# A change to a kernel

A Trainium2 kernel in raw Bass. Each change is traced through the code before it is run; then its result is given, and at the end why.

## The inputs

From the reference program:

~~~python
kernel_name = 'mk_gnn_preln_d2_gnn_r32_8e1ee1'
~~~

The reference program's inputs, by name, type and shape:

~~~text
x: float32 [256, 512]
src: int32 [4096]
dst: int32 [4096]
edge_attr_20: float32 [4096, 20]
edge_attr_4: float32 [4096, 4]
edge_weight: float32 [4096]
L0_gnn_weight: float32 [512, 512]
L0_gnn_bias: float32 [512]
L1_gnn_w_in2f_s: float32 [128, 32]
L1_gnn_w_in2f_v: float32 [128, 32]
L1_gnn_W1: float32 [20, 32]
L1_gnn_b1: float32 [32]
L1_gnn_W2: float32 [32, 192]
L1_gnn_b2: float32 [192]
L1_gnn_w_f2o1_s: float32 [64, 128]
L1_gnn_w_f2o1_v: float32 [64, 128]
L1_gnn_w_f2o2_s: float32 [128, 128]
L1_gnn_w_f2o2_v: float32 [128, 128]
~~~

## The kernel

This version passes the check below. Parts that the changes do not touch are left out, as marked.

~~~python
from contextlib import ExitStack
import math
import concourse.bass as bass
from concourse import mybir
P = 128
F32 = mybir.dt.float32
F32R = mybir.dt.float32r
BF16 = mybir.dt.bfloat16
I32 = mybir.dt.int32
ALU = mybir.AluOpType
ACT = mybir.ActivationFunctionType
NODES = 256
FEAT = 512
EDGES = 4096
B = FEAT // 4
F = 32
RADIAL = 20
NCH = NODES // P
KCH = FEAT // P
GROUPS = 4
CHUNKS = EDGES // (GROUPS * P)
TILES = GROUPS * CHUNKS
GLEN = EDGES // GROUPS
LN_EPS = 1e-5
H_SCALE = 1.0 / math.sqrt(B) / math.sqrt(2 * F)
IS3 = 1.0 / math.sqrt(3.0)
OUT_SCALE = 1.0 / math.sqrt(B)
# ... lines 28 to 34 stand in the diff
        def sem(name):
            return ctx.enter_context(nc.semaphore(name))
        bank = [ctx.enter_context(nc.psum_tensor(f"bank{i}", [P, 512], F32)) for i in range(8)]
        count_ps = [bank[0][:, 0:NODES], bank[1][:, 0:NODES]]
        h0t_ps = [bank[2][:], bank[3][:]]
        y_ps = [bank[4][:], bank[5][:]]
        z_ps = [bank[6][:], bank[7][:]]
        adj_ps = [bank[2][:, 0:NODES], bank[3][:, 0:NODES]]
        conv_ps = [bank[0][:], bank[1][:]]
        h1t_ps = [bank[2][:], bank[3][:]]
        h_ps = bank[4][:, 0:NCH * P]
        fil_ps = [bank[6][:], bank[7][:]]
        gath_ps = [bank[2][:], bank[3][:]]
        agg_ps = [bank[0][:, 0:NODES], bank[1][:, 0:NODES]]
# ... lines 49 to 54 stand in the diff
        ident = ident_wide[:, P:2 * P]
# ... lines 56 to 72 stand in the diff
        DT = sb("DT", [P, NCH, EDGES], BF16)
        stats = sb("stats", [P, NCH, 6])
# ... lines 75 to 95 stand in the diff
        z_abs = sb("z_abs", [P, GLEN])
# ... lines 97 to 117 stand in the diff
        t_abs, t_exp, t_ln, t_pos = (z_pos[:, i * NODES:(i + 1) * NODES] for i in range(4))
        os1 = sb("os1", [P, NODES])
# ... lines 120 to 145 stand in the diff
        block = ctx.enter_context(nc.Block())
        @block.sync
# ... lines 148 to 169 stand in the diff
                           allow_small_or_imprecise_dtypes=True).then_inc(iota_ready, 1)
            nc.gpsimd.memset(ident_wide[:], 0.0).then_inc(ident0, 1)
            pool.wait_ge(ident0, 1)
            nc.gpsimd.affine_select(out=ident_wide[:], in_=ident_wide[:], compare_op=ALU.not_equal, fill=1.0,
                                    base=P, pattern=[[-1, 3 * P]], channel_multiplier=1).then_inc(ident_ready, 1)
            nc.gpsimd.iota(node_id[:], [[P, NCH]], base=0, channel_multiplier=1,
                           allow_small_or_imprecise_dtypes=True).then_inc(iota_ready, 1)
            pool.wait_ge(ident_ready, 1)
# ... lines 178 to 199 stand in the diff
                nc.gpsimd.tensor_tensor(hid[:, cols], z_abs[:, cols], z_pos[:, cols], ALU.add).then_inc(hid_ready, 1)
            pool.wait_ge(in_bias, 16)
            pool.wait_ge(in_x, 16)
            pool.wait_ge(stats_done, NCH)
# ... lines 204 to 211 stand in the diff
            act.wait_ge(negmean_ready, 1)
            for c in range(NCH):
# ... lines 214 to 220 stand in the diff
            for n in range(2):
                cols = slice(512 * n, 512 * n + 512)
                act.wait_ge(z_done, n + 1)
                nc.scalar.activation(z_abs[:, cols], z_ps[n], ACT.Abs, bias=b1).then_inc(z_abs_ready, 1)
                nc.scalar.activation(z_pos[:, cols], z_ps[n], ACT.Relu, bias=b1).then_inc(z_free, 1)
                act.wait_ge(z_abs_ready, n + 1)
                nc.scalar.activation(z_abs[:, cols], z_abs[:, cols], ACT.Exp, scale=-1.0).then_inc(z_exp_ready, 1)
# ... lines 228 to 255 stand in the diff
                nc.scalar.copy(M_hi[:, k % 2], M[:, k % 2]).then_inc(mhi_ready, 1)
            act.wait_ge(scat_done, CHUNKS)
            nc.scalar.copy(agg_sb[:, 0], agg_ps[0]).then_inc(agg_ready, 1)
            act.wait_ge(os1_done, 1)
            nc.scalar.activation(t_abs, os1_ps, ACT.Abs).then_inc(t_abs_ready, 1)
            act.wait_ge(t_abs_ready, 1)
            nc.scalar.activation(t_exp, t_abs, ACT.Exp, scale=-1.0).then_inc(t_exp_ready, 1)
            act.wait_ge(t_exp_ready, 1)
            nc.scalar.activation(t_ln, t_exp, ACT.Ln, bias=half[:], scale=0.5).then_inc(t_ln_ready, 1)
        @block.vector
# ... lines 266 to 272 stand in the diff
            dve.wait_ge(stats_done, NCH)
            for c in range(NCH):
# ... lines 275 to 289 stand in the diff
            dve.wait_ge(adjsum_done, 1)
            dve.wait_ge(ident_ready, 1)
            for c in range(NCH):
                nc.vector.scalar_tensor_tensor(out=adj[:, c], in0=adj_ps[c], scalar=1.0,
                                               in1=ident_wide[:, P - P * c:3 * P - P * c], op0=ALU.min, op1=ALU.add,
                                               accum_out=degs[:, c:c + 1]).then_inc(adj_ready, 1)
# ... lines 296 to 344 stand in the diff
            dve.wait_ge(h_done, 2)
            for c in range(NCH):
                nc.vector.tensor_scalar(H[:, c], h_ps[:, c * P:(c + 1) * P], rstd1[:, c:c + 1], H_SCALE, ALU.mult,
                                        ALU.mult).then_inc(H_ready, 1)
# ... lines 349 to 351 left out
            nc.vector.tensor_tensor(H_rest[:], H[:], H_part[:, 0], ALU.subtract).then_inc(H_rest_ready, 1)
            dve.wait_ge(H_rest_ready, 1)
# ... lines 354 to 374 stand in the diff
                gath = gath_ps[b].rearrange("p (t c f) -> p t c f", t=GROUPS, c=4)
                dve.wait_ge(gath_done, k + 1)
# ... lines 377 to 382 stand in the diff
                nc.vector.tensor_tensor(M[:, b, :, 3:8:2], gath[:, :, 1:4],
                                        QW[:, ts, 0:1, F:2 * F].to_broadcast([P, GROUPS, 3, F]),
                                        ALU.mult).then_inc(m_ready, 1)
                dve.wait_ge(dot_step, 2 * k + 1)
                nc.vector.tensor_tensor(dot2, dot3[:, :, 0], dot3[:, :, 1], ALU.add).then_inc(dot_step, 1)
                dve.wait_ge(dot_step, 2 * k + 2)
                nc.vector.tensor_tensor(M[:, b, :, 1], dot2, dot3[:, :, 2], ALU.add).then_inc(m_ready, 1)
            def low_parts(k):
                b = k % 2
                dve.wait_ge(mhi_ready, k + 1)
                if k >= 2:
                    dve.wait_ge(scat_done, k - 1)
# ... lines 395 to 401 stand in the diff
            dve.wait_ge(scat_done, CHUNKS)
            nc.vector.tensor_copy(agg_sb[:, 1], agg_ps[1]).then_inc(agg_ready, 1)
            dve.wait_ge(t_abs_ready, 1)
            nc.vector.tensor_scalar(t_pos, os1_ps, 0.0, None, ALU.max).then_inc(t_pos_ready, 1)
            dve.wait_ge(t_pos_ready, 1)
            dve.wait_ge(t_ln_ready, 1)
            nc.vector.tensor_tensor(os1[:], t_ln, t_pos, ALU.add).then_inc(os1_ready, 1)
            for c in range(NCH):
# ... lines 410 to 448 stand in the diff
                nc.tensor.matmul(adj_ps[c], ident_b[:], count_b[:, c], start=True, stop=False)
                for j in range(NCH):
                    last = nc.tensor.matmul(adj_ps[c][:, j * P:(j + 1) * P], count_b[:, j, c * P:(c + 1) * P],
# ... lines 452 to 477 stand in the diff
                pe.wait_ge(h1_ready, c + 1)
                for n in range(4):
# ... lines 480 to 487 stand in the diff
                                            h1t[:, c, n * P:(n + 1) * P], w, start=True, stop=True)
                last.then_inc(h_done, 1)
            def gather(k):
# ... lines 491 to 498 stand in the diff
                    t = k * GROUPS + g
                    for n in range(3 * NCH):
                        c, part = n % NCH, n // NCH
                        last = nc.tensor.matmul(gath_ps[k % 2][:, g * P:(g + 1) * P], DT[:, c, t * P:(t + 1) * P],
                                                H_part[:, part, c], start=n == 0, stop=n == 3 * NCH - 1)
                last.then_inc(gath_done, 1)
            def scatter(k):
                pe.wait_ge(mhi_ready, k + 1)
                pe.wait_ge(sr_ready, k + 1)
                for part in (M_hi, M_lo):
                    if part is M_lo:
                        pe.wait_ge(mlo_ready, k + 1)
                    for g in range(GROUPS):
                        t = k * GROUPS + g
                        for half_ in range(2):
                            rows = part[:, k % 2, g, 4 * half_:4 * half_ + 4].rearrange("p m f -> p (m f)")
                            last = nc.tensor.matmul(agg_ps[half_], rows, S_r[:, t],
                                                    start=t == 0 and part is M_hi,
# ... lines 517 to 529 stand in the diff
            pe.wait_ge(o2s_ready, 1)
            for c in range(NCH):
# ... lines 532 to 543 stand in the diff
        a = np.asarray(a)
        a = a.reshape((GROUPS, CHUNKS, P) + a.shape[1:])
        a = np.moveaxis(a, (2, 1, 0), (0, 1, 2))
        return np.ascontiguousarray(a.reshape((P, TILES) + a.shape[3:]))
    src, dst = np.asarray(i["src"]), np.asarray(i["dst"])
    w1 = np.asarray(i["L1_gnn_W1"])
    w1_diag = np.zeros((GROUPS * RADIAL, P), w1.dtype)
    for g in range(GROUPS):
# ... lines 552 to 557 stand in the diff
    pack[:, W_IN_V:W_IN_V + F] = i["L1_gnn_w_in2f_v"]
    pack[:, W_O1VT:W_O1VT + P] = np.tile(np.asarray(i["L1_gnn_w_f2o1_v"]).T, (1, 2))
    pack[:, W_O2V:W_O2V + P] = i["L1_gnn_w_f2o2_v"]
    pack[:, W_O2S:W_O2S + P] = i["L1_gnn_w_f2o2_s"]
    pack[0:2 * F, W_O1S:W_O1S + P] = i["L1_gnn_w_f2o1_s"]
    pack[:, W_B1] = np.tile(np.asarray(i["L1_gnn_b1"]), GROUPS)
    return {
        "x": np.asarray(i["x"]),
        "idx": np.concatenate([tiles(src), tiles(dst)], axis=1),
        "dst_row": dst.reshape(GROUPS, CHUNKS, P).transpose(1, 0, 2).reshape(1, EDGES),
# ... lines 568 to 574 stand in the diff
        "gcn_b": np.asarray(i["L0_gnn_bias"]).reshape(1, FEAT),
    }
def kernel(**inputs):
    import numpy as np
# ... lines 579 to 591 left out
~~~

## The check

Each version is built for the chip and then run in the instruction-level simulator with its race detector on. The run must end, and the outputs must be finite and agree with the reference within bounds. A version can fail by a data race, a semaphore race, a deadlock, NaN or inf, wrong values, a read of memory that it has not written, or a refusal by the build. The simulator fills memory that was never written with NaN and refuses most reads of bytes that still belong to an earlier tile. The race detector takes semaphore waits and drains, with what follows from them, as order. Queue order serves between TensorE's matmuls and transposes, except in the row-tile case below; on another engine it does not order a compute instruction's write after an earlier compute instruction's read, whatever the distance. It also counts as data races, when nothing orders them, two engines on one PSUM bank and 32-partition quadrant, reads included; two matmuls from different row tiles of one tiling mode into one bank and quadrant; and two Pool instructions in which different Q7 cores both read or both write the same 16 partitions, the cores being counted from each operand's start partition. A wait on an engine's compute instruction covers its earlier compute instructions. Most reads of SBUF or PSUM bytes last written under another tensor's name are refused, padding included.

## Change 1, to the kernel above

~~~diff
--- before.py
+++ after.py
@@ -28,7 +28,7 @@
 W_IN_S, W_IN_V, W_O1VT, W_O2V, W_O2S, W_O1S, W_B1 = 0, 32, 64, 192, 320, 448, 576
 W_PACK = 577
 FIL_ORDER = (0, 3, 2, 1)
-def gnn_kernel(nc, x, idx, dst_row, edge_cols, radial, w1_diag, w2_rep, b2_row, w_pack, gcn_w, gcn_b, out):
+def gnn_kernel(nc, x, idx, dst_row, edge_cols, radial, w1_diag, w2_diag, b2_row, w_pack, gcn_w, gcn_b, out):
     with ExitStack() as ctx:
         def sb(name, shape, dt=F32):
             return ctx.enter_context(nc.sbuf_tensor(name, shape, dt))
@@ -49,6 +49,7 @@
         wvv_ps = bank[5][:, 0:P]
         os1_ps = bank[4][:, 0:NODES]
         fin_ps = [bank[6][:], bank[7][:]]
+        os2_ps = bank[5][:, 0:NODES]
         iota_b = sb("iota_b", [P, NODES], BF16)
         node_id = sb("node_id", [P, NCH])
         ident_wide = sb("ident_wide", [P, 3 * P])
@@ -56,17 +57,15 @@
         ident_b = sb("ident_b", [P, P], BF16)
         ones3 = sb("ones3", [3, P], BF16)
         idx_i = sb("idx_i", [P, 2 * TILES], I32)
-        idx_f = sb("idx_f", [P, 2 * TILES])
-        dst_low = sb("dst_low", [P, EDGES // 2], I32)
+        idx_b = sb("idx_b", [P, 2 * TILES, 2], BF16)
         edge_sb = sb("edge_sb", [P, 5 * TILES])
         w1_sb = sb("w1_sb", [GROUPS * RADIAL, P])
-        w2_sb = sb("w2_sb", [P, 4 * F])
         b2_sb = sb("b2_sb", [3, 4 * F])
         wp = sb("wp", [P, W_PACK])
-        gw = sb("gw", [P, KCH, FEAT])
+        gw_hi = sb("gw_hi", [P, KCH, FEAT], F32R)
+        gw_lo = sb("gw_lo", [P, KCH, FEAT], F32R)
         bias_sb = sb("bias_sb", [P, FEAT])
         x_sb = sb("x_sb", [P, NCH, FEAT])
-        dst_high = gw[:].rearrange("p k n -> p (k n)").bitcast(I32)
         S = sb("S", [P, TILES, NODES], BF16)
         D = sb("D", [P, TILES, NODES], BF16)
         S_r = sb("S_r", [P, TILES, NODES], F32R)
@@ -75,21 +74,25 @@
         mv = sb("mv", [P, NCH, 2])
         negmean = sb("negmean", [P, NCH])
         h0 = sb("h0", [P, NCH, FEAT])
-        h0t = sb("h0t", [P, NCH, FEAT])
+        h0t_hi = sb("h0t_hi", [P, NCH, FEAT], F32R)
+        h0t_lo = sb("h0t_lo", [P, NCH, FEAT], F32R)
         count_b = sb("count_b", [P, NCH, NODES], BF16)
-        adj = sb("adj", [P, NCH, NODES])
+        adj = sb("adj", [P, NCH, NODES], F32R)
         degs = sb("degs", [P, 2 * NCH])
         roots = sb("roots", [P, 2 * NCH])
         rsq = sb("rsq", [P, 2 * NCH])
-        y_s = sb("y_s", [P, NCH, FEAT])
+        y_hi = sb("y_hi", [P, NCH, FEAT], F32R)
+        y_lo = sb("y_lo", [P, NCH, FEAT], F32R)
         x1 = sb("x1", [P, NCH, FEAT])
         stats1 = sb("stats1", [P, NCH, 6])
         mv1 = sb("mv1", [P, NCH, 2])
-        negmean1 = sb("negmean1", [P, NCH])
+        sum1 = sb("sum1", [P, NCH])
+        mean1 = sb("mean1", [P, NCH])
         var1 = sb("var1", [P, NCH])
         std1 = sb("std1", [P, NCH])
         rstd1 = sb("rstd1", [P, NCH])
-        h1, h1t = h0, h0t
+        h1 = h0
+        h1t = sb("h1t", [P, NCH, FEAT])
         H = sb("H", [P, NCH, P])
         H_rest = sb("H_rest", [P, NCH, P])
         H_part = sb("H_part", [P, 3, NCH, P], BF16)
@@ -97,21 +100,26 @@
         radial_sb = z_abs[0:GROUPS * RADIAL]
         z_pos = sb("z_pos", [P, GLEN])
         hid = sb("hid", [P, GLEN])
-        w2_diag = sb("w2_diag", [P, GROUPS * 4 * F])
-        b2_s = sb("b2_s", [3, 4 * F])
-        b2_rest = sb("b2_rest", [3, 2, 4 * F])
+        w2_sb = sb("w2_sb", [P, GROUPS * 4 * F])
+        b2_rest = sb("b2_rest", [3, 4 * F])
         b2_part = sb("b2_part", [3, 3, 4 * F], BF16)
-        b2_acc = sb("b2_acc", [3, 2, 4 * F])
+        b2_row_part = sb("b2_row_part", [3, 3, 4 * F], BF16)
+        b2_sum = sb("b2_sum", [3, 4 * F])
         b2_sel = sb("b2_sel", [3, GROUPS, 4 * F], BF16)
         q = sb("q", [P, TILES, 4])
         QW = sb("QW", [P, TILES, 4, 2 * F])
+        fil_sb = sb("fil_sb", [P, 2, 512])
+        early = QW[:].rearrange("p t c f -> p (t c f)")
+        gw = early[:, 0:2048].rearrange("p (k n) -> p k n", k=KCH)
+        dst_b = early[:, 2048:4096].bitcast(BF16)
+        dst_all = early[:, 4096:8192].bitcast(I32)
         free = D[:].rearrange("p t n -> p (t n)").bitcast(F32)
         M = free[:, 0:2048].rearrange("p (b t m f) -> p b t m f", b=2, t=GROUPS, m=8)
         dot3 = free[:, 2048:2432].rearrange("p (t c f) -> p t c f", t=GROUPS, c=3)
         dot2 = free[:, 2432:2560].rearrange("p (t f) -> p t f", t=GROUPS)
         out_sb = free[:, 2560:3584].rearrange("p (c f) -> p c f", c=NCH)
-        M_hi = sb("M_hi", [P, 2, GROUPS, 8, F], F32R)
-        M_lo = sb("M_lo", [P, 2, GROUPS, 8, F], F32R)
+        M_hi, M_lo = (part[:].rearrange("p k n -> p (k n)").rearrange("p (b t m f) -> p b t m f", b=2, t=GROUPS, m=8)
+                      for part in (gw_hi, gw_lo))
         wvv = sb("wvv", [P, 3, P])
         o2s = sb("o2s", [P, P])
         agg_sb = sb("agg_sb", [P, 2, NODES])
@@ -120,26 +128,27 @@
         half = sb("half", [P, 1])
         half_ready = sem("half_ready")
         in_idx, in_x, in_edge, in_radial, in_w1 = map(sem, ("in_idx", "in_x", "in_edge", "in_radial", "in_w1"))
-        in_gw, in_pack, in_w2, in_b2, in_bias, in_dst = map(sem, ("in_gw", "in_pack", "in_w2", "in_b2", "in_bias", "in_dst"))
-        out_done, in_dst_high = sem("out_done"), sem("in_dst_high")
+        in_gw, in_gw2, in_pack, in_w2, in_b2, in_bias, in_dst = map(sem, ("in_gw", "in_gw2", "in_pack", "in_w2", "in_b2", "in_bias", "in_dst"))
+        out_done = sem("out_done")
         iota_ready, ident0, ident_ready, identb_ready = map(sem, ("iota_ready", "ident0", "ident_ready", "identb_ready"))
-        idxf_ready, onehots_ready, dt_ready, sr_ready = map(sem, ("idxf_ready", "onehots_ready", "dt_ready", "sr_ready"))
+        idxb_ready, onehots_ready, dt_ready, sr_ready = map(sem, ("idxb_ready", "onehots_ready", "dt_ready", "sr_ready"))
         stats_done, mv_done, negmean_ready, h0_ready = map(sem, ("stats_done", "mv_done", "negmean_ready", "h0_ready"))
-        h0t_done, h0t_ready, y_done, counts_done = map(sem, ("h0t_done", "h0t_ready", "y_done", "counts_done"))
+        h0t_done, h0t_ready, h0t_lo_ready, gw_hi_ready, gw_lo_ready, y_done, counts_done = map(sem, ("h0t_done", "h0t_ready", "h0t_lo_ready", "gw_hi_ready", "gw_lo_ready", "y_done", "counts_done"))
         count_ready, adjsum_done, adj_ready, degs_ready = map(sem, ("count_ready", "adjsum_done", "adj_ready", "degs_ready"))
-        roots_ready, rsq_ready, ys_ready, conv_done = map(sem, ("roots_ready", "rsq_ready", "ys_ready", "conv_done"))
+        roots_ready, rsq_ready, yhi_ready, ylo_ready, conv_done = map(sem, ("roots_ready", "rsq_ready", "yhi_ready", "ylo_ready", "conv_done"))
         xb_ready, x1_ready, stats1_done, mv1_done = map(sem, ("xb_ready", "x1_ready", "stats1_done", "mv1_done"))
-        negmean1_ready, var1_ready, std1_ready, rstd1_ready = map(sem, ("negmean1_ready", "var1_ready", "std1_ready", "rstd1_ready"))
-        h1_ready, h1t_done, h1t_ready, h_done = map(sem, ("h1_ready", "h1t_done", "h1t_ready", "h_done"))
+        var1_ready, std1_ready, rstd1_ready = map(sem, ("var1_ready", "std1_ready", "rstd1_ready"))
+        h1_ready, h1t_done, h_done = map(sem, ("h1_ready", "h1t_done", "h_done"))
+        h1t_ready = [sem(f"h1t{c}_ready") for c in range(NCH)]
         H_ready, H_rest_ready, H_part_ready = map(sem, ("H_ready", "H_rest_ready", "H_part_ready"))
         z_done, z_abs_ready, z_exp_ready, z_ln_ready, z_free = map(sem, ("z_done", "z_abs_ready", "z_exp_ready", "z_ln_ready", "z_free"))
-        hid_ready, w2_zeroed, w2_ready, b2_step, b2_ready = map(sem, ("hid_ready", "w2_zeroed", "w2_ready", "b2_step", "b2_ready"))
+        hid_ready, b2_step, b2_ready, dstb_ready, filsb_ready, sum1_ready, o1s_ready = map(sem, ("hid_ready", "b2_step", "b2_ready", "dstb_ready", "filsb_ready", "sum1_ready", "o1s_ready"))
         q_ready, fil_done, qw_ready = map(sem, ("q_ready", "fil_done", "qw_ready"))
         gath_done, gath_used, dot_step, m_ready, mhi_ready, mlo_ready, scat_done = map(
             sem, ("gath_done", "gath_used", "dot_step", "m_ready", "mhi_ready", "mlo_ready", "scat_done"))
         wvv_zeroed, wvv_done, wvv_ready, o2s_ready, agg_ready, os1_done = map(sem, ("wvv_zeroed", "wvv_done", "wvv_ready", "o2s_ready", "agg_ready", "os1_done"))
-        t_abs_ready, t_exp_ready, t_ln_ready, t_pos_ready, os1_ready, fin_done, out_ready = map(
-            sem, ("t_abs_ready", "t_exp_ready", "t_ln_ready", "t_pos_ready", "os1_ready", "fin_done", "out_ready"))
+        t_abs_ready, t_exp_ready, t_ln_ready, t_pos_ready, os1_ready, fin_done, os2_done, out_ready = map(
+            sem, ("t_abs_ready", "t_exp_ready", "t_ln_ready", "t_pos_ready", "os1_ready", "fin_done", "os2_done", "out_ready"))
         x_v = x.rearrange("(c p) f -> p c f", p=P)
         out_v = out.rearrange("(c p) f -> p c f", p=P)
         gw_v = gcn_w.rearrange("(k p) n -> p k n", p=P)
@@ -148,22 +157,22 @@
         def _(sp):
             sp.dma_start(idx_i[:], idx).then_inc(in_idx, 16)
             sp.dma_start(x_sb[:], x_v).then_inc(in_x, 16)
-            sp.dma_start(gw[:, 0:2], gw_v[:, 0:2]).then_inc(in_gw, 16)
-            sp.dma_start(gw[:, 2:4], gw_v[:, 2:4]).then_inc(in_gw, 16)
             sp.dma_start(w1_sb[:], w1_diag).then_inc(in_w1, 16)
             sp.dma_start(radial_sb, radial).then_inc(in_radial, 16)
+            sp.dma_start(gw[:, 0:2], gw_v[:, 0:2]).then_inc(in_gw, 16)
+            sp.dma_start(gw[:, 2:4], gw_v[:, 2:4]).then_inc(in_gw2, 16)
             sp.dma_start(wp[:], w_pack).then_inc(in_pack, 16)
             sp.dma_start(edge_sb[:], edge_cols).then_inc(in_edge, 16)
-            sp.dma_start(w2_sb[:], w2_rep).then_inc(in_w2, 16)
             sp.dma_start(b2_sb[:], b2_row.to_broadcast([3, 4 * F])).then_inc(in_b2, 16)
+            sp.dma_start(dst_all, dst_row.to_broadcast([P, EDGES])).then_inc(in_dst, 16)
+            sp.dma_start(w2_sb[:], w2_diag).then_inc(in_w2, 16)
             sp.dma_start(bias_sb[:], gcn_b.to_broadcast([P, FEAT])).then_inc(in_bias, 16)
-            sp.dma_start(dst_low[:], dst_row[:, 0:EDGES // 2].to_broadcast([P, EDGES // 2])).then_inc(in_dst, 16)
-            sp.wait_ge(y_done, NCH)
-            sp.dma_start(dst_high, dst_row[:, EDGES // 2:EDGES].to_broadcast([P, EDGES // 2])).then_inc(in_dst_high, 16)
             for c in range(NCH):
                 sp.wait_ge(out_ready, c + 1)
-                sp.dma_start(out_v[:, c], out_sb[:, c]).then_inc(out_done, 16)
-            sp.wait_ge(out_done, 16 * NCH)
+                sp.dma_start(out_v[:, c, B:FEAT], out_sb[:, c, B:FEAT]).then_inc(out_done, 16)
+            sp.wait_ge(out_ready, NCH + 1)
+            sp.dma_start(out_v[:, :, 0:B], out_sb[:, :, 0:B]).then_inc(out_done, 16)
+            sp.wait_ge(out_done, 16 * (NCH + 1))
         @block.gpsimd
         def _(pool):
             nc.gpsimd.iota(iota_b[:], [[1, NODES]], base=0, channel_multiplier=0,
@@ -178,22 +187,10 @@
             nc.gpsimd.tensor_copy(ident_b[:], ident).then_inc(identb_ready, 1)
             nc.gpsimd.memset(ones3[:], 1.0).then_inc(b2_ready, 1)
             nc.gpsimd.memset(wvv[:], 0.0).then_inc(wvv_zeroed, 1)
-            nc.gpsimd.memset(w2_diag[:], 0.0).then_inc(w2_zeroed, 1)
-            pool.wait_ge(w2_zeroed, 1)
-            pool.wait_ge(in_w2, 16)
-            for g in range(GROUPS):
-                rows = slice(F * g, F * g + F)
-                col = g * 4 * F
-                if g >= 1:
-                    pool.wait_ge(w2_ready, 2 * g)
-                nc.gpsimd.tensor_copy(w2_diag[rows, col:col + 3 * F], w2_sb[rows, 0:3 * F]).then_inc(w2_ready, 1)
-                nc.gpsimd.tensor_scalar(w2_diag[rows, col + 3 * F:col + 4 * F], w2_sb[rows, 3 * F:4 * F], IS3, None,
-                                        ALU.mult).then_inc(w2_ready, 1)
-            pool.wait_ge(w2_ready, 2 * GROUPS)
-            pool.wait_ge(in_edge, 16)
-            nc.gpsimd.tensor_tensor(q[:], edge_sb[:, 0:4 * TILES].rearrange("p (t c) -> p t c", c=4),
-                                    edge_sb[:, 4 * TILES:5 * TILES, None].to_broadcast([P, TILES, 4]),
-                                    ALU.mult).then_inc(q_ready, 1)
+            for n, ready in enumerate((in_gw, in_gw2)):
+                pool.wait_ge(gw_hi_ready, n + 1)
+                nc.gpsimd.tensor_tensor(gw_lo[:, 2 * n:2 * n + 2], gw[:, 2 * n:2 * n + 2],
+                                        gw_hi[:, 2 * n:2 * n + 2].bitcast(F32), ALU.subtract).then_inc(gw_lo_ready, 1)
             for n in range(2):
                 cols = slice(512 * n, 512 * n + 512)
                 pool.wait_ge(z_ln_ready, n + 1)
@@ -204,8 +201,48 @@
             pool.wait_ge(h0_ready, NCH)
             nc.gpsimd.tensor_tensor(x_sb[:], x_sb[:], bias_sb[:, None, :].to_broadcast([P, NCH, FEAT]),
                                     ALU.add).then_inc(xb_ready, 1)
+            pool.wait_ge(in_edge, 16)
+            nc.gpsimd.tensor_tensor(q[:], edge_sb[:, 0:4 * TILES].rearrange("p (t c) -> p t c", c=4),
+                                    edge_sb[:, 4 * TILES:5 * TILES, None].to_broadcast([P, TILES, 4]),
+                                    ALU.mult).then_inc(q_ready, 1)
+            pool.wait_ge(in_b2, 16)
+            pool.wait_ge(q_ready, 1)
+            nc.gpsimd.tensor_copy(b2_part[:, 0], b2_sb[:]).then_inc(b2_step, 1)
+            pool.wait_ge(b2_step, 1)
+            nc.gpsimd.tensor_tensor(b2_rest[:], b2_sb[:], b2_part[:, 0], ALU.subtract).then_inc(b2_step, 1)
+            pool.wait_ge(b2_step, 2)
+            nc.gpsimd.tensor_copy(b2_part[:, 1], b2_rest[:]).then_inc(b2_step, 1)
+            pool.wait_ge(b2_step, 3)
+            nc.gpsimd.tensor_tensor(b2_part[:, 2], b2_rest[:], b2_part[:, 1], ALU.subtract).then_inc(b2_step, 1)
+            pool.wait_ge(b2_step, 4)
+            nc.gpsimd.tensor_tensor(b2_row_part[:], b2_part[:],
+                                    ident_wide[0:3, P:P + 3, None].to_broadcast([3, 3, 4 * F]),
+                                    ALU.mult).then_inc(b2_step, 1)
+            pool.wait_ge(b2_step, 5)
+            nc.gpsimd.tensor_tensor(b2_sum[:], b2_row_part[:, 0], b2_row_part[:, 1], ALU.add).then_inc(b2_step, 1)
+            pool.wait_ge(b2_step, 6)
+            nc.gpsimd.tensor_tensor(b2_sel[:], b2_sum[:, None, :].to_broadcast([3, GROUPS, 4 * F]),
+                                    b2_row_part[:, 2:3].to_broadcast([3, GROUPS, 4 * F]), ALU.add).then_inc(b2_ready, 1)
             pool.wait_ge(in_pack, 16)
+            pool.wait_ge(b2_ready, 2)
             nc.gpsimd.tensor_scalar(o2s[:], wp[:, W_O2S:W_O2S + P], OUT_SCALE, None, ALU.mult).then_inc(o2s_ready, 1)
+            pool.wait_ge(o2s_ready, 1)
+            nc.gpsimd.tensor_scalar(wp[F:2 * F, W_O1S:W_O1S + P], wp[F:2 * F, W_O1S:W_O1S + P], IS3, None,
+                                    ALU.mult).then_inc(o1s_ready, 1)
+            pool.wait_ge(o1s_ready, 1)
+            pool.wait_ge(q_ready, 1)
+            pool.wait_ge(gw_lo_ready, 2)
+            for k in range(CHUNKS):
+                ts = slice(k * GROUPS, (k + 1) * GROUPS)
+                fil = fil_sb[:, k % 2].rearrange("p (t h f) -> p t h f", t=GROUPS, h=2)
+                pool.wait_ge(filsb_ready, k + 1)
+                if k == 2:
+                    pool.wait_ge(dt_ready, NCH)
+                nc.gpsimd.tensor_tensor(QW[:, ts, 0], fil[:, :, 0], q[:, ts, 0:1].to_broadcast([P, GROUPS, 2 * F]),
+                                        ALU.mult).then_inc(qw_ready, 1)
+                nc.gpsimd.tensor_tensor(QW[:, ts, 1:4], fil[:, :, 1:2].to_broadcast([P, GROUPS, 3, 2 * F]),
+                                        q[:, ts, 1:4, None].to_broadcast([P, GROUPS, 3, 2 * F]),
+                                        ALU.mult).then_inc(qw_ready, 1)
         @block.scalar
         def _(act):
             nc.scalar.preload_act_table_set("natural_log_exp_and_others")
@@ -214,7 +251,10 @@
                 nc.scalar.activation(h0[:, c], x_sb[:, c], ACT.Relu, bias=negmean[:, c:c + 1]).then_inc(h0_ready, 1)
             for c in range(NCH):
                 act.wait_ge(h0t_done, c + 1)
-                nc.scalar.copy(h0t[:, c], h0t_ps[c]).then_inc(h0t_ready, 1)
+                nc.scalar.copy(h0t_hi[:, c], h0t_ps[c]).then_inc(h0t_ready, 1)
+            for n, ready in enumerate((in_gw, in_gw2)):
+                act.wait_ge(ready, 16)
+                nc.scalar.copy(gw_hi[:, 2 * n:2 * n + 2], gw[:, 2 * n:2 * n + 2]).then_inc(gw_hi_ready, 1)
             act.wait_ge(in_pack, 16)
             act.wait_ge(half_ready, 1)
             b1 = wp[:, W_B1:W_B1 + 1]
@@ -228,28 +268,39 @@
                 act.wait_ge(z_exp_ready, n + 1)
                 nc.scalar.activation(z_abs[:, cols], z_abs[:, cols], ACT.Ln, bias=half[:], scale=0.5).then_inc(z_ln_ready, 1)
             nc.scalar.preload_act_table_set("sqrt_and_others")
-            for k in range(5):
+            act.wait_ge(in_dst, 16)
+            for n in range(2):
+                cols = slice(2048 * n, 2048 * n + 2048)
+                nc.scalar.copy(dst_b[:, cols], dst_all[:, cols]).then_inc(dstb_ready, 1)
+            act.wait_ge(degs_ready, 2)
+            nc.scalar.activation(roots[:], degs[:], ACT.Sqrt).then_inc(roots_ready, 1)
+            def scatter_onehots(k):
                 act.wait_ge(onehots_ready, k + 1)
                 nc.scalar.copy(S_r[:, k * GROUPS:(k + 1) * GROUPS], S[:, k * GROUPS:(k + 1) * GROUPS]).then_inc(sr_ready, 1)
-            act.wait_ge(degs_ready, 2)
-            nc.scalar.activation(roots[:], degs[:], ACT.Sqrt).then_inc(roots_ready, 1)
-            act.wait_ge(y_done, 2)
-            act.wait_ge(rsq_ready, 1)
-            nc.scalar.activation(y_s[:, 1], y_ps[1], ACT.Copy, scale=rsq[:, 3:4]).then_inc(ys_ready, 1)
+            def filters_out(k):
+                act.wait_ge(fil_done, k + 1)
+                if k >= 2:
+                    act.wait_ge(qw_ready, 2 * k - 2)
+                nc.scalar.copy(fil_sb[:, k % 2], fil_ps[k % 2]).then_inc(filsb_ready, 1)
+            for k in range(4):
+                scatter_onehots(k)
+            filters_out(0)
+            filters_out(1)
+            act.wait_ge(h1t_done, 1)
+            nc.scalar.copy(h1t[:, 0], h1t_ps[0]).then_inc(h1t_ready[0], 1)
             act.wait_ge(var1_ready, 1)
             nc.scalar.activation(std1[:], var1[:], ACT.Sqrt).then_inc(std1_ready, 1)
             nc.scalar.preload_act_table_set("natural_log_exp_and_others")
-            act.wait_ge(h1t_done, 1)
-            nc.scalar.copy(h1t[:, 0], h1t_ps[0]).then_inc(h1t_ready, 1)
-            for k in range(5, CHUNKS):
-                act.wait_ge(onehots_ready, k + 1)
-                nc.scalar.copy(S_r[:, k * GROUPS:(k + 1) * GROUPS], S[:, k * GROUPS:(k + 1) * GROUPS]).then_inc(sr_ready, 1)
+            act.wait_ge(wvv_zeroed, 1)
             act.wait_ge(wvv_done, 1)
-            act.wait_ge(wvv_zeroed, 1)
             nc.scalar.mul(wvv[2 * F:P, 0:3:2], wvv_ps[2 * F:P, None, :].to_broadcast([2 * F, 2, P]),
                           OUT_SCALE).then_inc(wvv_ready, 1)
             nc.scalar.mul(wvv[0:2 * F, 1], wvv_ps[0:2 * F], OUT_SCALE).then_inc(wvv_ready, 1)
             for k in range(CHUNKS):
+                if k + 2 < CHUNKS:
+                    filters_out(k + 2)
+                if k + 4 < CHUNKS:
+                    scatter_onehots(k + 4)
                 act.wait_ge(m_ready, 3 * k + 3)
                 if k >= 2:
                     act.wait_ge(scat_done, k - 1)
@@ -266,7 +317,19 @@
         def _(dve):
             nc.vector.memset(half[:], 0.5).then_inc(half_ready, 1)
             dve.wait_ge(in_idx, 16)
-            nc.vector.tensor_copy(idx_f[:], idx_i[:]).then_inc(idxf_ready, 1)
+            nc.vector.tensor_copy(idx_b[:], idx_i[:, :, None].to_broadcast([P, 2 * TILES, 2])).then_inc(idxb_ready, 1)
+            dve.wait_ge(idxb_ready, 1)
+            dve.wait_ge(iota_ready, 1)
+            def onehots(k):
+                for side, hot in enumerate((S, D)):
+                    first = side * TILES + k * GROUPS
+                    last = nc.vector.tensor_tensor(
+                        hot[:, k * GROUPS:(k + 1) * GROUPS].rearrange("p t (n two) -> p t n two", two=2),
+                        idx_b[:, first:first + GROUPS, None, :].to_broadcast([P, GROUPS, NODES // 2, 2]),
+                        iota_b[:, None, :].to_broadcast([P, GROUPS, NODES]).rearrange("p t (n two) -> p t n two", two=2),
+                        ALU.is_equal)
+                last.then_inc(onehots_ready, 1)
+            onehots(0)
             dve.wait_ge(in_x, 16)
             for c in range(NCH):
                 nc.vector.bn_stats(stats[:, c], x_sb[:, c]).then_inc(stats_done, 1)
@@ -275,15 +338,14 @@
                 nc.vector.bn_aggr(mv[:, c], stats[:, c]).then_inc(mv_done, 1)
             dve.wait_ge(mv_done, NCH)
             nc.vector.tensor_scalar(negmean[:], mv[:, :, 0], -1.0, None, ALU.mult).then_inc(negmean_ready, 1)
-            dve.wait_ge(idxf_ready, 1)
-            dve.wait_ge(iota_ready, 2)
-            for k in range(CHUNKS):
-                for g in range(GROUPS):
-                    t = k * GROUPS + g
-                    nc.vector.tensor_scalar(S[:, t], iota_b[:], idx_f[:, t:t + 1], None, ALU.is_equal)
-                    last = nc.vector.tensor_scalar(D[:, t], iota_b[:], idx_f[:, TILES + t:TILES + t + 1], None,
-                                                   ALU.is_equal)
-                last.then_inc(onehots_ready, 1)
+            for k in range(1, 5):
+                onehots(k)
+            for c in range(NCH):
+                dve.wait_ge(h0t_ready, c + 1)
+                nc.vector.tensor_tensor(h0t_lo[:, c], h0t_ps[c], h0t_hi[:, c].bitcast(F32),
+                                        ALU.subtract).then_inc(h0t_lo_ready, 1)
+            for k in range(5, CHUNKS):
+                onehots(k)
             dve.wait_ge(counts_done, 1)
             for c in range(NCH):
                 nc.vector.tensor_scalar(count_b[:, c], count_ps[c], 1.0, None, ALU.min).then_inc(count_ready, 1)
@@ -296,49 +358,44 @@
             dve.wait_ge(adj_ready, NCH)
             nc.vector.scalar_tensor_tensor(out=degs[:, NCH:2 * NCH], in0=mv[:, :, 1], scalar=LN_EPS,
                                            in1=degs[:, 0:NCH], op0=ALU.add, op1=ALU.mult).then_inc(degs_ready, 2)
+            dve.wait_ge(dstb_ready, 2)
+            dve.wait_ge(iota_ready, 2)
+            nc.vector.tensor_scalar(DT[:, 0], dst_b, node_id[:, 0:1], None, ALU.is_equal).then_inc(dt_ready, 1)
             dve.wait_ge(roots_ready, 1)
             nc.vector.reciprocal(rsq[:], roots[:]).then_inc(rsq_ready, 1)
             dve.wait_ge(rsq_ready, 1)
-            dve.wait_ge(y_done, 1)
-            nc.vector.tensor_scalar(y_s[:, 0], y_ps[0], rsq[:, 2:3], None, ALU.mult).then_inc(ys_ready, 1)
-            dve.wait_ge(in_b2, 16)
-            nc.vector.tensor_copy(b2_s[:, 0:3 * F], b2_sb[:, 0:3 * F]).then_inc(b2_step, 1)
-            nc.vector.tensor_scalar(b2_s[:, 3 * F:4 * F], b2_sb[:, 3 * F:4 * F], IS3, None, ALU.mult).then_inc(b2_step, 1)
-            dve.wait_ge(b2_step, 2)
-            nc.vector.tensor_copy(b2_part[:, 0], b2_s[:]).then_inc(b2_step, 1)
-            dve.wait_ge(b2_step, 3)
-            nc.vector.tensor_tensor(b2_rest[:, 0], b2_s[:], b2_part[:, 0], ALU.subtract).then_inc(b2_step, 1)
-            nc.vector.tensor_scalar(b2_acc[:, 0], b2_part[:, 0], ident_wide[0:3, P:P + 1], None, ALU.mult).then_inc(b2_step, 1)
-            dve.wait_ge(b2_step, 5)
-            nc.vector.tensor_copy(b2_part[:, 1], b2_rest[:, 0]).then_inc(b2_step, 1)
-            dve.wait_ge(b2_step, 6)
-            nc.vector.tensor_tensor(b2_part[:, 2], b2_rest[:, 0], b2_part[:, 1], ALU.subtract).then_inc(b2_step, 1)
-            nc.vector.scalar_tensor_tensor(out=b2_acc[:, 1], in0=b2_part[:, 1], scalar=ident_wide[0:3, P + 1:P + 2],
-                                           in1=b2_acc[:, 0], op0=ALU.mult, op1=ALU.add).then_inc(b2_step, 1)
-            dve.wait_ge(b2_step, 8)
-            nc.vector.scalar_tensor_tensor(out=b2_rest[:, 1], in0=b2_part[:, 2], scalar=ident_wide[0:3, P + 2:P + 3],
-                                           in1=b2_acc[:, 1], op0=ALU.mult, op1=ALU.add).then_inc(b2_step, 1)
-            dve.wait_ge(b2_step, 9)
-            nc.vector.tensor_copy(b2_sel[:], b2_rest[:, 1:2].to_broadcast([3, GROUPS, 4 * F])).then_inc(b2_ready, 1)
-            dve.wait_ge(in_dst, 16)
-            for c in range(NCH):
-                nc.vector.tensor_scalar(DT[:, c, 0:EDGES // 2], dst_low[:], node_id[:, c:c + 1], None,
-                                        ALU.is_equal).then_inc(dt_ready, 1)
+            for c in range(NCH):
+                if c == 1:
+                    nc.vector.tensor_scalar(DT[:, 1], dst_b, node_id[:, 1:2], None, ALU.is_equal).then_inc(dt_ready, 1)
+                dve.wait_ge(y_done, c + 1)
+                scale = rsq[:, NCH + c:NCH + c + 1]
+                nc.vector.tensor_scalar(y_hi[:, c], y_ps[c], scale, None, ALU.mult).then_inc(yhi_ready, 1)
+                dve.wait_ge(yhi_ready, c + 1)
+                nc.vector.scalar_tensor_tensor(out=y_lo[:, c], in0=y_ps[c], scalar=scale,
+                                               in1=y_hi[:, c].bitcast(F32), op0=ALU.mult,
+                                               op1=ALU.subtract).then_inc(ylo_ready, 1)
             dve.wait_ge(xb_ready, 1)
             for c in range(NCH):
                 dve.wait_ge(conv_done, c + 1)
                 nc.vector.scalar_tensor_tensor(out=x1[:, c], in0=conv_ps[c], scalar=rsq[:, c:c + 1], in1=x_sb[:, c],
-                                               op0=ALU.mult, op1=ALU.add).then_inc(x1_ready, 1)
+                                               op0=ALU.mult, op1=ALU.add,
+                                               accum_out=sum1[:, c:c + 1]).then_inc(x1_ready, 1)
                 dve.wait_ge(x1_ready, c + 1)
+                nc.vector.tensor_scalar(mean1[:, c:c + 1], sum1[:, c:c + 1], 1.0 / FEAT, None,
+                                        ALU.mult).then_inc(sum1_ready, 1)
+                dve.wait_ge(sum1_ready, c + 1)
+                nc.vector.tensor_scalar(h1[:, c], x1[:, c], mean1[:, c:c + 1], 0.0, ALU.subtract,
+                                        ALU.max).then_inc(h1_ready, 1)
+            for c in range(NCH):
+                if c == 1:
+                    dve.wait_ge(h1t_done, 2)
+                    nc.vector.tensor_copy(h1t[:, 1], h1t_ps[1]).then_inc(h1t_ready[1], 1)
                 nc.vector.bn_stats(stats1[:, c], x1[:, c]).then_inc(stats1_done, 1)
-                dve.wait_ge(stats1_done, c + 1)
+            dve.wait_ge(stats1_done, NCH)
+            for c in range(NCH):
                 nc.vector.bn_aggr(mv1[:, c], stats1[:, c]).then_inc(mv1_done, 1)
-                dve.wait_ge(mv1_done, c + 1)
-                nc.vector.tensor_scalar(h1[:, c], x1[:, c], mv1[:, c, 0:1], 0.0, ALU.subtract,
-                                        ALU.max).then_inc(h1_ready, 1)
+            dve.wait_ge(mv1_done, NCH)
             nc.vector.tensor_scalar(var1[:], mv1[:, :, 1], LN_EPS, None, ALU.add).then_inc(var1_ready, 1)
-            dve.wait_ge(h1t_done, 2)
-            nc.vector.tensor_copy(h1t[:, 1], h1t_ps[1]).then_inc(h1t_ready, 1)
             dve.wait_ge(std1_ready, 1)
             nc.vector.reciprocal(rstd1[:], std1[:]).then_inc(rstd1_ready, 1)
             dve.wait_ge(rstd1_ready, 1)
@@ -354,21 +411,6 @@
             nc.vector.tensor_copy(H_part[:, 1], H_rest[:]).then_inc(H_part_ready, 1)
             dve.wait_ge(H_part_ready, 2)
             nc.vector.tensor_tensor(H_part[:, 2], H_rest[:], H_part[:, 1], ALU.subtract).then_inc(H_part_ready, 1)
-            dve.wait_ge(in_dst_high, 16)
-            for c in range(NCH):
-                nc.vector.tensor_scalar(DT[:, c, EDGES // 2:EDGES], dst_high, node_id[:, c:c + 1], None,
-                                        ALU.is_equal).then_inc(dt_ready, 1)
-            def filters(k):
-                ts = slice(k * GROUPS, (k + 1) * GROUPS)
-                fil = fil_ps[k % 2].rearrange("p (t h f) -> p t h f", t=GROUPS, h=2)
-                dve.wait_ge(fil_done, k + 1)
-                if k == 0:
-                    dve.wait_ge(q_ready, 1)
-                nc.vector.tensor_tensor(QW[:, ts, 0], fil[:, :, 0], q[:, ts, 0:1].to_broadcast([P, GROUPS, 2 * F]),
-                                        ALU.mult).then_inc(qw_ready, 1)
-                nc.vector.tensor_tensor(QW[:, ts, 1:4], fil[:, :, 1:2].to_broadcast([P, GROUPS, 3, 2 * F]),
-                                        q[:, ts, 1:4, None].to_broadcast([P, GROUPS, 3, 2 * F]),
-                                        ALU.mult).then_inc(qw_ready, 1)
             def messages(k):
                 ts = slice(k * GROUPS, (k + 1) * GROUPS)
                 b = k % 2
@@ -377,6 +419,8 @@
                 dve.wait_ge(qw_ready, 2 * k + 2)
                 if k >= 2:
                     dve.wait_ge(mlo_ready, k - 1)
+                if k >= 1:
+                    dve.wait_ge(m_ready, 3 * k)
                 nc.vector.tensor_tensor(dot3, gath[:, :, 1:4], QW[:, ts, 1:4, F:2 * F], ALU.mult).then_inc(dot_step, 1)
                 nc.vector.tensor_tensor(M[:, b, :, 0:8:2], gath[:, :, 0:1].to_broadcast([P, GROUPS, 4, F]),
                                         QW[:, ts, :, 0:F], ALU.mult).then_inc(m_ready, 1)
@@ -395,7 +439,6 @@
                 nc.vector.tensor_tensor(M_lo[:, b], M[:, b], M_hi[:, b].bitcast(F32), ALU.subtract).then_inc(mlo_ready, 1)
             for k in range(CHUNKS + 1):
                 if k < CHUNKS:
-                    filters(k)
                     messages(k)
                 if k >= 1:
                     low_parts(k - 1)
@@ -410,39 +453,51 @@
                 dve.wait_ge(fin_done, c + 1)
                 nc.vector.tensor_tensor(out_sb[:, c, B:FEAT].rearrange("p (d c) -> p d c", c=3),
                                         fin_ps[c][:, B:FEAT].rearrange("p (c d) -> p d c", c=3),
-                                        x1[:, c, B:FEAT].rearrange("p (d c) -> p d c", c=3), ALU.add)
-                nc.vector.tensor_tensor(out_sb[:, c, 0:B], fin_ps[c][:, 0:B], x1[:, c, 0:B],
+                                        x1[:, c, B:FEAT].rearrange("p (d c) -> p d c", c=3),
                                         ALU.add).then_inc(out_ready, 1)
+            dve.wait_ge(os2_done, 1)
+            nc.vector.tensor_tensor(out_sb[:, :, 0:B], os2_ps.rearrange("p (c d) -> p c d", c=NCH), x1[:, :, 0:B],
+                                    ALU.add).then_inc(out_ready, 1)
         @block.tensor
         def _(pe):
-            pe.wait_ge(ident_ready, 1)
-            for c in range(NCH):
-                pe.wait_ge(h0_ready, c + 1)
-                for k in range(KCH):
-                    last = nc.tensor.transpose(h0t_ps[c][:, k * P:(k + 1) * P], h0[:, c, k * P:(k + 1) * P], ident)
-                last.then_inc(h0t_done, 1)
-            pe.wait_ge(in_w1, 16)
-            pe.wait_ge(in_radial, 16)
-            for n in range(2):
-                nc.tensor.matmul(z_ps[n], w1_sb[:], radial_sb[:, 512 * n:512 * n + 512], start=True,
-                                 stop=True).then_inc(z_done, 1)
-            for k in range(CHUNKS):
+            def count(k):
                 pe.wait_ge(onehots_ready, k + 1)
                 for g in range(GROUPS):
                     t = k * GROUPS + g
                     for c in range(NCH):
                         last = nc.tensor.matmul(count_ps[c], S[:, t, c * P:(c + 1) * P], D[:, t],
                                                 start=t == 0, stop=t == TILES - 1)
-            last.then_inc(counts_done, 1)
+                if k == CHUNKS - 1:
+                    last.then_inc(counts_done, 1)
+            count(0)
+            pe.wait_ge(in_w1, 16)
+            pe.wait_ge(in_radial, 16)
+            for n in range(2):
+                nc.tensor.matmul(z_ps[n], w1_sb[:], radial_sb[:, 512 * n:512 * n + 512], start=True,
+                                 stop=True).then_inc(z_done, 1)
+            pe.wait_ge(ident_ready, 1)
+            for c in range(NCH):
+                pe.wait_ge(h0_ready, c + 1)
+                for k in range(KCH):
+                    last = nc.tensor.transpose(h0t_ps[c][:, k * P:(k + 1) * P], h0[:, c, k * P:(k + 1) * P], ident)
+                last.then_inc(h0t_done, 1)
+            for k in range(1, CHUNKS):
+                count(k)
             def convolve_weights(c):
                 pe.wait_ge(h0t_ready, c + 1)
-                for k in range(KCH):
-                    last = nc.tensor.matmul(y_ps[c], h0t[:, c, k * P:(k + 1) * P], gw[:, k], start=k == 0,
-                                            stop=k == KCH - 1)
+                n = 0
+                for a, b in ((h0t_hi, gw_hi), (h0t_lo, gw_hi), (h0t_hi, gw_lo)):
+                    if a is h0t_hi:
+                        pe.wait_ge(gw_hi_ready if b is gw_hi else gw_lo_ready, 2)
+                    else:
+                        pe.wait_ge(h0t_lo_ready, c + 1)
+                    for k in range(KCH):
+                        last = nc.tensor.matmul(y_ps[c], a[:, c, k * P:(k + 1) * P], b[:, k], start=n == 0,
+                                                stop=n == 3 * KCH - 1)
+                        n += 1
                 last.then_inc(y_done, 1)
-            pe.wait_ge(in_gw, 32)
             convolve_weights(0)
-            pe.wait_ge(h0t_ready, 2)
+            pe.wait_ge(h0t_lo_ready, 2)
             pe.wait_ge(count_ready, 2)
             pe.wait_ge(identb_ready, 1)
             for c in range(NCH):
@@ -452,26 +507,31 @@
                                             ident_b[:], start=False, stop=j == NCH - 1)
             last.then_inc(adjsum_done, 1)
             convolve_weights(1)
-            pe.wait_ge(ys_ready, 2)
-            for c in range(NCH):
-                for j in range(NCH):
-                    last = nc.tensor.matmul(conv_ps[c], adj[:, j, c * P:(c + 1) * P], y_s[:, j], start=j == 0,
-                                            stop=j == NCH - 1)
-                last.then_inc(conv_done, 1)
+            n = 0
+            for j in range(NCH):
+                for part in (y_hi, y_lo):
+                    pe.wait_ge(yhi_ready if part is y_hi else ylo_ready, j + 1)
+                    for c in range(NCH):
+                        last = nc.tensor.matmul(conv_ps[c], adj[:, j, c * P:(c + 1) * P], part[:, j], start=n == 0,
+                                                stop=n == 2 * NCH - 1)
+                        if n == 2 * NCH - 1:
+                            last.then_inc(conv_done, 1)
+                    n += 1
             def filter_out(k):
                 pe.wait_ge(hid_ready, k // 4 + 1)
                 if k == 0:
                     pe.wait_ge(z_free, 2)
-                    pe.wait_ge(w2_ready, 2 * GROUPS)
+                    pe.wait_ge(in_w2, 16)
                     pe.wait_ge(b2_ready, 2)
                 if k >= 2:
-                    pe.wait_ge(qw_ready, 2 * k - 2)
-                nc.tensor.matmul(fil_ps[k % 2], hid[:, k * P:(k + 1) * P], w2_diag[:], start=True, stop=False)
+                    pe.wait_ge(filsb_ready, k - 1)
+                nc.tensor.matmul(fil_ps[k % 2], hid[:, k * P:(k + 1) * P], w2_sb[:], start=True, stop=False)
                 nc.tensor.matmul(fil_ps[k % 2], ones3[:], b2_sel[:].rearrange("p g f -> p (g f)"), start=False,
                                  stop=True).then_inc(fil_done, 1)
             filter_out(0)
             filter_out(1)
             pe.wait_ge(in_pack, 16)
+            pe.wait_ge(ylo_ready, 2)
             nc.tensor.matmul(wvv_ps, wp[:, W_O1VT:W_O1VT + P], wp[:, W_O2V:W_O2V + P], start=True,
                              stop=True).then_inc(wvv_done, 1)
             for c in range(NCH):
@@ -480,8 +540,9 @@
                     part = h1[:, c, 0:B] if n == 0 else h1[:, c, B + n - 1:FEAT:3]
                     last = nc.tensor.transpose(h1t_ps[c][:, n * P:(n + 1) * P], part, ident)
                 last.then_inc(h1t_done, 1)
-            for c in range(NCH):
-                pe.wait_ge(h1t_ready, 2)
+            pe.wait_ge(ylo_ready, 2)
+            for c in range(NCH):
+                pe.wait_ge(h1t_ready[c], 1)
                 for n in range(4):
                     w = wp[:, W_IN_S:W_IN_S + F] if n == 0 else wp[:, W_IN_V:W_IN_V + F]
                     last = nc.tensor.matmul(h_ps[:, c * P + n * F:c * P + (n + 1) * F],
@@ -491,8 +552,6 @@
                 if k == 0:
                     pe.wait_ge(H_part_ready, 3)
                     pe.wait_ge(dt_ready, 2)
-                if k == CHUNKS // 2:
-                    pe.wait_ge(dt_ready, 2 * NCH)
                 if k >= 2:
                     pe.wait_ge(m_ready, 3 * (k - 1))
                 for g in range(GROUPS):
@@ -517,13 +576,15 @@
                                                     stop=t == TILES - 1 and part is M_lo)
                 last.then_inc(scat_done, 1)
             gather(0)
+            gather(1)
             for k in range(CHUNKS):
                 if k + 2 < CHUNKS:
                     filter_out(k + 2)
-                if k + 1 < CHUNKS:
-                    gather(k + 1)
                 scatter(k)
+                if k + 2 < CHUNKS:
+                    gather(k + 2)
             pe.wait_ge(agg_ready, 2)
+            pe.wait_ge(o1s_ready, 1)
             nc.tensor.matmul(os1_ps, wp[:, W_O1S:W_O1S + P], agg_sb[:, 0], start=True,
                              stop=True).then_inc(os1_done, 1)
             pe.wait_ge(wvv_ready, 2)
@@ -532,12 +593,14 @@
                 nodes = slice(c * P, (c + 1) * P)
                 nc.tensor.matmul(fin_ps[c][:, B:2 * B], agg_sb[:, 0, nodes], wvv[:, 0], start=True, stop=True)
                 nc.tensor.matmul(fin_ps[c][:, 2 * B:4 * B], agg_sb[:, 1, nodes],
-                                 wvv[:, 1:3].rearrange("p d n -> p (d n)"), start=True, stop=True)
+                                 wvv[:, 1:3].rearrange("p d n -> p (d n)"), start=True,
+                                 stop=True).then_inc(fin_done, 1)
             pe.wait_ge(os1_ready, 1)
             for c in range(NCH):
-                nc.tensor.matmul(fin_ps[c][:, 0:B], os1[:, c * P:(c + 1) * P], o2s[:], start=True,
-                                 stop=True).then_inc(fin_done, 1)
-_INS = ["x", "idx", "dst_row", "edge_cols", "radial", "w1_diag", "w2_rep", "b2_row", "w_pack", "gcn_w", "gcn_b"]
+                last = nc.tensor.matmul(os2_ps[:, c * P:(c + 1) * P], os1[:, c * P:(c + 1) * P], o2s[:], start=True,
+                                        stop=True)
+            last.then_inc(os2_done, 1)
+_INS = ["x", "idx", "dst_row", "edge_cols", "radial", "w1_diag", "w2_diag", "b2_row", "w_pack", "gcn_w", "gcn_b"]
 def lay_out(i):
     import numpy as np
     def tiles(a):
@@ -552,6 +615,9 @@
         w1_diag[g * RADIAL:(g + 1) * RADIAL, g * F:(g + 1) * F] = w1
     w2 = np.asarray(i["L1_gnn_W2"]).reshape(F, F, 6)[:, :, list(FIL_ORDER)]
     w2 = w2.transpose(0, 2, 1).reshape(F, 4 * F)
+    w2_diag = np.zeros((P, GROUPS * 4 * F), w2.dtype)
+    for g in range(GROUPS):
+        w2_diag[g * F:(g + 1) * F, g * 4 * F:(g + 1) * 4 * F] = w2
     b2 = np.asarray(i["L1_gnn_b2"]).reshape(F, 6)[:, list(FIL_ORDER)].T.reshape(1, 4 * F)
     pack = np.zeros((P, W_PACK), w1.dtype)
     pack[:, W_IN_S:W_IN_S + F] = i["L1_gnn_w_in2f_s"]
@@ -568,7 +634,7 @@
         "edge_cols": np.concatenate([tiles(i["edge_attr_4"]).reshape(P, 4 * TILES), tiles(i["edge_weight"])], axis=1),
         "radial": np.asarray(i["edge_attr_20"]).reshape(GROUPS, GLEN, RADIAL).transpose(0, 2, 1).reshape(-1, GLEN),
         "w1_diag": w1_diag,
-        "w2_rep": np.tile(w2, (GROUPS, 1)),
+        "w2_diag": w2_diag,
         "b2_row": b2,
         "w_pack": pack,
         "gcn_w": np.asarray(i["L0_gnn_weight"]),
~~~

### Trace

1. Hunks in order.
 - Signature: w2_diag replaces w2_rep.
 - PSUM: os2_ps on bank 5.
 - SBUF: idx_b, gw_hi/gw_lo, h0t_hi/lo, y_hi/lo, h1t, sum1, mean1, b2_row_part, b2_sum and fil_sb are new. gw, dst_b and dst_all become views of QW. M_hi/M_lo become views of gw_hi/gw_lo.
 - Semaphores follow.
 - SP: DMAs reordered, output split in three.
 - Pool: gw_lo, the b2 split, scaling of W_O1S, the QW products.
 - ACT: gw_hi, dst_b, filter copies.
 - DVE: batched one-hots, h0t_lo, y split, mean from accum_out.
 - PE: interleaved counts, three-pass y, hi/lo conv, gather two ahead, separate os2.
 - Host: w2_diag.

2. Space, bytes per partition. Removed: 256+8192+512+8192+4096+4096+2048+512+1024+1024+8+16384 = 46344. Added: 256+16384+8192+8192+16+4096+2048+512+768+512+4096 = 45072. The total shrinks.

3. The QW overlay. QW holds 32·4·64 = 8192 floats, 1024 per chunk. gw is 0:2048 (chunks 0, 1), dst_b 2048:4096 (chunks 2, 3), dst_all 4096:8192 (chunks 4 to 7). Can Pool overwrite a live view? gw is read by ACT and Pool; before k=0 stand `gw_hi_ready, n + 1` up to 2 and `pool.wait_ge(gw_lo_ready, 2)`. For k=2, `pool.wait_ge(dt_ready, NCH)` means both DT writes are done. DVE reached those after `dstb_ready, 2`, so ACT's reads of dst_all are done too. The loads are covered by in_gw, in_gw2 and in_dst on ACT. All views share the tensor QW, so no name changes.

4. M_hi and M_lo over gw_hi and gw_lo: 2·4·8·32 = 2048 floats, an exact fit. ACT's first write to M_hi follows m_ready 3. DVE issues that after waiting `y_done` 2, the last PE read of the gw halves. M_lo is written by DVE behind the same wait. This overlay is ordered.

5. One-hots: idx_b is [P,64,2]; side 0, k=7 starts at 28, side 1 at 60, both in range. `iota_ready, 1` replaces 2: can node_id's increment meet it? Both are Pool, and Pool waits ident0, behind iota_b, before node_id. Indices below 256 are exact in bf16. DT waits iota_ready 2.

6. h0t and y. DVE waits h0t_ready before reading the same PSUM bank ACT copied, so banks 2 and 3 never have two readers unordered. adj_ps reuses them after `h0t_lo_ready, 2`, itself behind h0t_ready 2. The y passes have n 0..11 with stop at 11, gated on gw_hi_ready 2, h0t_lo_ready c+1 and gw_lo_ready 2. VectorE takes one PSUM input in each new subtraction, which the Trainium skill's PSUM page requires.

7. Conv: does removal of ys_ready lose adj's order? yhi_ready follows rsq, roots, degs and adj_ready, so adj is finished. conv_ps[0] and [1] sit in different banks, each started at n=0 and stopped at n=3; conv_done 1 frees bank 0 while PE may write bank 1. rsq columns 2 and 3 match the old ones. wvv_ps (bank 5) and h_ps (bank 4) follow ylo_ready 2.

8. Mean: x1's accum_out has op1=add, as the adj sum does; mean1 waits x1_ready and h1 waits sum1_ready. h1 over h0 follows h0t_done through ACT's h0t_ready. h1t is separate, and its two halves have their own semaphores, since ACT and DVE write them.

9. Pool hazards among Q7 cores. The o1s instruction starts at partition 32, so core counting differs from full-width ones. `o2s_ready, 1` stands before it and `o1s_ready, 1` after. The b2 operands start at partition 0, with b2_step 1 to 6 between dependents. ident row p selects part p, so b2_sel is right. The Trainium skill's GPSIMD page says consecutive Pool instructions are no barrier; the waits supply it.

10. IS3 moved: block 3 of the filter feeds only dot3, thus M index 1, which is rows 32:64 of agg half 0. Scaling wp[F:2F] in W_O1S multiplies exactly those rows. PE waits o1s_ready. b2 and W2 both lose the factor, so values agree.

11. Pipeline. PE issues filter_out 0 and 1, gathers 0 and 1, then per k filter_out(k+2), scatter(k), gather(k+2).
 - k=0: filter_out(2) waits filsb_ready 1. ACT issues filters_out(2) on fil_done 3 and qw_ready 2, then waits m_ready 3. DVE messages(0) needs gath_done 1 and qw_ready 2; it does not depend on later work.
 - k=3: ACT filters_out(5) needs fil_done 6 and qw_ready 8. Pool chunk 3 needs filsb_ready 4 from ACT's k=1. PE reaches filter_out(5) after scatter(2), needing mhi 3 and mlo 3, both earlier. gather(5) waits m_ready 12, chunks 0 to 3.
 - k=7: no new filter or gather; scatter(7) needs mhi_ready 8, sr_ready 8 and mlo_ready 8; DVE's k=8 trip supplies mlo 8.
 No cycle. dot3 reuse closes on `m_ready, 3 * k`.

12. fin over fil banks 6, 7: filter_out waits only to filsb_ready 6, so are copies 6 and 7 done? scatter(7)'s mhi_ready 8 comes from an ACT instruction after both copies. A wait on an engine's compute instruction covers its earlier compute instructions.

13. Tail. os2 in bank 5 follows `wvv_ready, 2`; DVE meanwhile reads banks 6 and 7. fin_done is on the second matmul of each c, and its start flag clears bits, not data. out_ready rises to 3, all DVE; out_done reaches 48 as waited.

14. The riskiest new access is Pool writing QW over the gw and dst views; gw_lo_ready 2 and dt_ready 2 close it. F32R output from Pool in gw_lo remains a residual doubt, where the Trainium skill does not say. No step leads to a fault, so the forecast is a pass.

Verdict before the run: it passes the check (chance of passing: 82 in 100).

### Result

The version passed the check.

## Why change 1 passed

A near version failed with a semaphore race:

~~~text
SemaphoreRace: PE (I-634) waits for semaphore $152 h1t_ready >= 1, which can be met by Activation (I-196) (incremented it to 1) and also by DVE (I-334) (incremented it to 2): on hardware the wait may pass after either.
~~~

From that version to this one (the hunks that bear on the fault; 2 others are left out):

~~~diff
--- before.py
+++ after.py
@@ -138,6 +138,7 @@
         roots_ready, rsq_ready, yhi_ready, ylo_ready, conv_done = map(sem, ("roots_ready", "rsq_ready", "yhi_ready", "ylo_ready", "conv_done"))
         xb_ready, x1_ready, stats1_done, mv1_done = map(sem, ("xb_ready", "x1_ready", "stats1_done", "mv1_done"))
-        negmean1_ready, var1_ready, std1_ready, rstd1_ready = map(sem, ("negmean1_ready", "var1_ready", "std1_ready", "rstd1_ready"))
-        h1_ready, h1t_done, h1t_ready, h_done = map(sem, ("h1_ready", "h1t_done", "h1t_ready", "h_done"))
+        var1_ready, std1_ready, rstd1_ready = map(sem, ("var1_ready", "std1_ready", "rstd1_ready"))
+        h1_ready, h1t_done, h_done = map(sem, ("h1_ready", "h1t_done", "h_done"))
+        h1t_ready = [sem(f"h1t{c}_ready") for c in range(NCH)]
         H_ready, H_rest_ready, H_part_ready = map(sem, ("H_ready", "H_rest_ready", "H_part_ready"))
         z_done, z_abs_ready, z_exp_ready, z_ln_ready, z_free = map(sem, ("z_done", "z_abs_ready", "z_exp_ready", "z_ln_ready", "z_free"))
@@ -287,5 +288,5 @@
             filters_out(1)
             act.wait_ge(h1t_done, 1)
-            nc.scalar.copy(h1t[:, 0], h1t_ps[0]).then_inc(h1t_ready, 1)
+            nc.scalar.copy(h1t[:, 0], h1t_ps[0]).then_inc(h1t_ready[0], 1)
             act.wait_ge(var1_ready, 1)
             nc.scalar.activation(std1[:], var1[:], ACT.Sqrt).then_inc(std1_ready, 1)
@@ -389,5 +390,5 @@
                 if c == 1:
                     dve.wait_ge(h1t_done, 2)
-                    nc.vector.tensor_copy(h1t[:, 1], h1t_ps[1]).then_inc(h1t_ready, 1)
+                    nc.vector.tensor_copy(h1t[:, 1], h1t_ps[1]).then_inc(h1t_ready[1], 1)
                 nc.vector.bn_stats(stats1[:, c], x1[:, c]).then_inc(stats1_done, 1)
             dve.wait_ge(stats1_done, NCH)
@@ -540,5 +543,5 @@
             pe.wait_ge(ylo_ready, 2)
             for c in range(NCH):
-                pe.wait_ge(h1t_ready, c + 1)
+                pe.wait_ge(h1t_ready[c], 1)
                 for n in range(4):
                     w = wp[:, W_IN_S:W_IN_S + F] if n == 0 else wp[:, W_IN_V:W_IN_V + F]
~~~

The easiest break was the hand-over of `h1t`. Its two halves are written by different engines: ACT runs `nc.scalar.copy(h1t[:, 0], h1t_ps[0])` after `h1t_done` 1, DVE runs `nc.vector.tensor_copy(h1t[:, 1], h1t_ps[1])` after `h1t_done` 2. Once both transposes are done, nothing orders ACT's copy before DVE's.

The near version incremented one `h1t_ready` from both and let PE wait `c + 1`. The message names PE (I-634) waiting for `h1t_ready >= 1`, which Activation (I-196) or DVE (I-334) can meet. If DVE came first, PE could read `h1t[:, 0]` unwritten; that order is not run.

The passing version has one semaphore per half, `.then_inc(h1t_ready[0], 1)` and `.then_inc(h1t_ready[1], 1)`, with `pe.wait_ge(h1t_ready[c], 1)`, so each wait has one possible incrementer. The kernel before the change shared a semaphore too, but PE waited for the full sum, `pe.wait_ge(h1t_ready, 2)`, before either half.

The deciding rule, that a wait must not be reachable through an increment it does not count, unless that increment is ordered after the wait or after the increments it counts, lies behind the message. The overlays hold for the reasons traced: `gw_lo_ready` 2 and `dt_ready` before Pool writes `QW`.

On a chip. No chip run of this version is shown, and a pass in the simulator leaves that open.

The trace in hindsight. Step 8 decided it: `h1t` is separate and "its two halves have their own semaphores, since ACT and DVE write them". It stops short of saying that a shared count of 1 would be ambiguous, and step 14 ranks the `QW` overlay as the riskiest access instead. The totals 46344 and 45072, `qw_ready` 8 for filter copy 5, `m_ready` 12 for gather 5 and `out_done` 48 recount correctly. The pass settles, for build and simulator only, step 14's doubt about Pool's F32R output in `gw_lo`.

To carry over. When a change replaces a wait for the full count of a semaphore that two engines increment by waits for partial counts, check which engine's increment can meet each one; a semaphore per producer leaves no choice.
